# A change to a kernel

A Trainium2 kernel in raw Bass. Each change is traced through the code before it is run; then its result is given, and at the end why.

## The inputs

From the reference program:

~~~python
kernel_name = 'mk_gnn_resnorm_d2_gnn_r32_3a46ba'
~~~

The reference program's inputs, by name, type and shape:

~~~text
x: float32 [50000, 160]
src: int32 [25000]
dst: int32 [25000]
edge_attr_16: float32 [25000, 16]
edge_attr_4: float32 [25000, 4]
edge_attr_64: float32 [25000, 64]
node_vec1: float32 [50000, 1]
L0_gnn_lin1_ws: float32 [64, 64]
L0_gnn_lin1_wv: float32 [32, 32]
L0_gnn_fc_w1: float32 [64, 64]
L0_gnn_fc_w2: float32 [64, 224]
L0_gnn_sc_ws: float32 [64, 96]
L0_gnn_sc_wv: float32 [32, 32]
L0_gnn_lin2_ws: float32 [96, 96]
L0_gnn_lin2_wv: float32 [128, 32]
L1_gnn_Wfc1: float32 [16, 64]
L1_gnn_Wfc2: float32 [64, 192]
L1_gnn_Wsc0: float32 [64, 64]
L1_gnn_Wsc1: float32 [32, 32]
L1_gnn_Wl1_0: float32 [64, 64]
L1_gnn_Wl1_1: float32 [32, 32]
L1_gnn_Wl2_s: float32 [96, 64]
L1_gnn_Wl2_v: float32 [96, 32]
L1_gnn_Wa: float32 [96, 1]
~~~

## The kernel

This version passes the check below. Parts that the changes do not touch are left out, as marked.

~~~python
import math
import numpy as np
import concourse.bass as bass
from concourse import mybir
from contextlib import ExitStack
F32 = mybir.dt.float32
I32 = mybir.dt.int32
ALU = mybir.AluOpType
ACT = mybir.ActivationFunctionType
P = 128
N, E = 50000, 25000
S, V = 64, 32
D = S + 3 * V
M = S + 2 * V
PAIR = 2 * P
NP = -(-E // PAIR)
T = 4
GROUP = T * P
NG = -(-N // GROUP)
N_PAD = NG * GROUP
ROWS = N_PAD + PAIR
H = 64
EPS = 1e-5
WARM = [6, 6]
LAYERS = [
    dict(R=64, W=224, SO=96, SG=96, ROW=192, cross=True),
    dict(R=16, W=192, SO=65, SG=64, ROW=162, cross=False),
]
def wait_count(eng, sem, n):
    if not isinstance(n, int) or n > 0:
        eng.wait_ge(sem, n)
def run_stages(eng, base, count, depth, stages):
    assert (count - depth) % 4 == 0
    for k in range(base, base + depth):
        for lag, f in stages:
            if k - lag >= base:
                f(k - lag, k - lag - base, (k - lag) % 4)
    with eng.Fori(base + depth, base + count - 3, 4) as i:
        for r in range(4):
            for lag, f in stages:
                f(i + (r - lag), i + (r - lag - base), (base + depth + r - lag) % 4)
    for k in range(base + count, base + count + depth):
        for lag, f in stages:
            if k - lag < base + count:
                f(k - lag, k - lag - base, (k - lag) % 4)
def landed(j, turn, ring, per=16):
    return (j - turn) * (per // ring) + per
def stored(n, turn):
    return 16 * len(range(turn, n, 4))
def program(nc, A, out):
    ctx = ExitStack()
    with ctx:
        def sb(name, shape, dt=F32):
            return ctx.enter_context(nc.sbuf_tensor(name, shape, dt))
        def two(name, shape, dt=F32):
            return [sb(f"{name}{u}", shape, dt) for u in range(2)] * 2
        def four(name, shape, dt=F32):
            return [sb(f"{name}{u}", shape, dt) for u in range(4)]
        def sem(name):
            return ctx.enter_context(nc.semaphore(name))
        def sem2(name):
            return [sem(f"{name}{u}") for u in range(2)] * 2
        def sem4(name):
            return [sem(f"{name}{u}") for u in range(4)]
        def dram(name, shape):
            return nc.dram_tensor(name, shape, F32, kind="Internal").ap()
        x1_rows = dram("x1_rows", (N_PAD, D))
        table = [dram(f"table{l}", (ROWS, LAYERS[l]["ROW"])) for l in range(2)]
        ident = sb("ident", [P, P])
        fc1 = [sb("fc1_0", [P, 2 * H]), sb("fc1_1", [32, 2 * H])]
        fc2 = [sb(f"fc2_{l}", [P, LAYERS[l]["W"]]) for l in range(2)]
        lin1_m = [sb(f"lin1_m{l}", [M, M]) for l in range(2)]
        lin1_z = [sb(f"lin1_z{l}", [2 * V, 2 * V]) for l in range(2)]
        mapA = [sb(f"mapA{l}", [P, LAYERS[l]["SO"] + V]) for l in range(2)]
        mapB = [sb(f"mapB{l}", [P, 3 * V]) for l in range(2)]
        mapC = sb("mapC", [3 * V, 3 * V])
        self_m = [sb(f"self_m{l}", [M, LAYERS[l]["SG"] + 2 * V]) for l in range(2)]
        self_z = [sb(f"self_z{l}", [T * V, T * V]) for l in range(2)]
        zeros = sb("zeros", [P, 16 * 192])
# ... lines 80 to 87 left out
        row_all = sb("row_all", [P, NP * 2], I32)
        dst_f = sb("dst_f", [P, NP * 2])
        to_spare = sb("to_spare", [P, NP * 2])
        a_all = sb("a_all", [P, NG, T])
        src_i = four("src_i", [P, 2], I32)
        xg = four("xg", [P, 2, D + 1])
        attrT = four("attrT", [P, P])
        dst_row = four("dst_row", [P, PAIR], I32)
        xgT = two("xgT", [P, 3, P])
        xz = two("xz", [P, 2, V])
        hidT = two("hidT", [P, P])
        hs = two("hs", [P, 2, D + 2 * V])
        mid = two("mid", [P, 2, 352])
        midT = two("midT", [P, 6, P])
        msg = [two(f"msg{l}_", [P, 2, LAYERS[l]["ROW"]]) for l in range(2)]
        pe1 = two("pe1", [P, 2, 3 * V])
        same0 = two("same0", [P, P])
        same1 = two("same1", [P, PAIR])
        sums = two("sums", [P, 2, 192])
        row_i = two("row_i", [P, 2], I32)
        prod = two("prod", [P, 2, 3 * V])
        crossA = two("crossA", [P, 2, 3 * V])
        crossB = two("crossB", [P, 2, 3 * V])
        dot = two("dot", [P, 2, V])
        is_later = two("is_later", [P, 2])
        step = two("step", [P, 2])
# ... lines 114 to 130 left out
        ps = ctx.enter_context(nc.psum_tensor("ps", [P, 8 * 512], F32))
        def bank(b, n=512):
            return ps[:, b * 512:b * 512 + n]
# ... lines 134 to 149 left out
        s_w = sem("weights_loaded")
        s_all = sem("edge_arrays_loaded")
        s_fill = sem("weights_cleared")
# ... lines 153 to 155 left out
        s_zero = [sem(f"table{l}_zeroed") for l in range(2)]
        s_src = sem4("src_loaded")
        s_attr = sem4("attr_loaded")
        s_drow = sem4("dst_row_loaded")
        s_gather = sem4("rows_gathered")
        s_scat = sem2("sums_scattered")
        s_ptick = sem("pool_waited")
# ... lines 163 to 166 left out
        s_xgT = sem("xg_turned")
# ... lines 168 to 173 left out
        s_ea = sem("edge_attr_scaled")
# ... lines 175 to 189 left out
        s_stepd = sem("step_to_spare_row")
        s_row = sem("table_rows_ready")
        s_sum = sem("pair_summed")
        s_sumsb = sem("pair_sums_copied")
# ... lines 194 to 216 left out
        loads = []
        for l, (w1, w2, l1s, l1v, scs, scv) in enumerate([
                ("L0_gnn_fc_w1", "L0_gnn_fc_w2", "L0_gnn_lin1_ws", "L0_gnn_lin1_wv", "L0_gnn_sc_ws", "L0_gnn_sc_wv"),
                ("L1_gnn_Wfc1", "L1_gnn_Wfc2", "L1_gnn_Wl1_0", "L1_gnn_Wl1_1", "L1_gnn_Wsc0", "L1_gnn_Wsc1")]):
            R = LAYERS[l]["R"]
            for t in range(2):
                loads.append((fc1[l][t * R:(t + 1) * R, t * H:(t + 1) * H], A[w1]))
                loads.append((fc2[l][t * H:(t + 1) * H, :], A[w2]))
            SG = LAYERS[l]["SG"]
            loads.append((lin1_m[l][0:S, 0:S], A[l1s]))
            loads.append((self_m[l][0:S, 0:SG], A[scs]))
            for c in range(2):
                q = slice(S + c * V, S + (c + 1) * V)
                loads.append((lin1_m[l][q, q], A[l1v]))
                loads.append((self_m[l][q, SG + c * V:SG + (c + 1) * V], A[scv]))
            for t in range(T):
                q = slice(t * V, (t + 1) * V)
                loads.append((self_z[l][q, q], A[scv]))
                if t < 2:
                    loads.append((lin1_z[l][q, q], A[l1v]))
        ws, wv = A["L0_gnn_lin2_ws"], A["L0_gnn_lin2_wv"]
        loads.append((mapA[0][0:96, 0:96], ws))
        for c in range(3):
            loads.append((mapC[c * V:(c + 1) * V, c * V:(c + 1) * V], wv[96:128, :]))
        ws, wv1 = A["L1_gnn_Wl2_s"], A["L1_gnn_Wl2_v"]
        loads.append((mapA[1][0:96, 0:1], A["L1_gnn_Wa"]))
        loads.append((mapA[1][0:96, 1:65], ws))
        for l, w in ((0, wv), (1, wv1)):
            SO = LAYERS[l]["SO"]
            loads.append((mapA[l][96:128, SO:SO + V], w[64:96, :]))
            loads.append((mapB[l][0:32, 0:32], w[64:96, :]))
            loads.append((mapB[l][32:64, 32:64], w[64:96, :]))
            loads.append((mapB[l][64:128, 64:96], w[0:64, :]))
# ... lines 250 to 258 left out
        for l in range(2):
            SG = LAYERS[l]["SG"]
# ... lines 261 to 263 left out
        cleared = [fc1[0], fc1[1], *lin1_m, *lin1_z, *self_m, *self_z,
                   mapA[0], mapA[1], mapB[0], mapB[1], mapC]
        block = ctx.enter_context(nc.Block())
        @block.sync
        def _(sp):
            sp.dma_start(dst_all[:, :], A["dst_col"]).then_inc(s_all, 16)
            sp.dma_start(attr_all[:, :, :].rearrange("p a b -> p (a b)"), A["attr6"]).then_inc(s_all, 16)
            sp.dma_start(a_all[:, :, :].rearrange("p g t -> p (g t)"), A["a_node"]).then_inc(s_all, 16)
            sp.wait_ge(s_fill, 1)
            for dst, src in loads:
                sp.dma_start(dst, src).then_inc(s_w, 16)
            for l in range(2):
                base = l * NP
                def load_src(j, m, u):
                    wait_count(sp, s_gather[u], landed(j - 4, u, 4, 32))
                    sp.dma_start(src_i[u][:, :], A["src_col"][bass.ds(m, 1)].rearrange("a p t -> p (a t)")).then_inc(s_src[u], 16)
                def load_attr(j, m, u):
                    wait_count(sp, s_hid, j - 3)
                    R2 = 2 * LAYERS[l]["R"]
                    sp.dma_start(attrT[u][0:R2, :], A[f"attrT{l}"][bass.ds(m, 1)].rearrange("a k e -> k (a e)")).then_inc(s_attr[u], 16)
                def load_dst_row(j, m, u):
                    wait_count(sp, s_same, j - 3)
                    sp.dma_start(dst_row[u][:, :], A["dst_row"][bass.ds(m, 1), :].partition_broadcast(P)).then_inc(s_drow[u], 16)
                def clear_table1(j, m, u):
                    sp.dma_start(table[1][bass.ds(m * GROUP, GROUP), :].rearrange("(p t) c -> p (t c)", t=T),
                                 zeros[:, 0:T * LAYERS[1]["ROW"]]).then_inc(s_zero[1], 16)
                assert NP == NG
                run_stages(sp, base, NP, 10, [(0, load_src), (0, load_attr), (4, load_dst_row)] + [(4, clear_table1)] * (l == 0))
                W = LAYERS[l]["ROW"]
                def load_turned(g, m, u):
                    wait_count(sp, s_xb, g - 3)
                    sp.dma_start(xT[u][:, :], A["xT"][bass.ds(m, 1)].rearrange("a k n -> k (a n)")).then_inc(s_nxT[u], 16)
                    sp.dma_start(zT[u][:, :], A["zT"][bass.ds(m, 1)].rearrange("a k n -> k (a n)")).then_inc(s_nxT[u], 16)
                def load_x1(g, m, u):
                    wait_count(sp, s_z1, g - 3 - NG)
                    sp.sem_inc(s_sptick, 1)
                    sp.dma_start(x1g[u][:, :, :].rearrange("p t c -> p (t c)"),
                                 x1_rows[bass.ds(m * GROUP, GROUP), :].rearrange("(p t) c -> p (t c)", t=T)).then_inc(s_nxT[u], 32)
                def load_table(g, m, u):
                    if isinstance(m, int) and m == 0:
                        for v in range(2):
                            sp.wait_ge(s_scat[v], (l + 1) * NP * 16)
                    wait_count(sp, s_res, g - 3)
                    sp.sem_inc(s_sptick, 1)
                    sp.dma_start(tab[u][:, :, :].rearrange("p t c -> p (t c)")[:, 0:T * W],
                                 table[l][bass.ds(m * GROUP, GROUP), :].rearrange("(p t) c -> p (t c)", t=T)).then_inc(s_nx[u], 16)
                if l == 0:
                    run_stages(sp, 0, NG, 10, [(0, load_turned), (2, load_table)])
                    sp.dma_start(table[1][N_PAD:ROWS, :].rearrange("(p t) c -> p (t c)", p=P),
                                 zeros[:, 0:2 * LAYERS[1]["ROW"]]).then_inc(s_zero[1], 16)
                else:
                    for u in range(4):
                        sp.wait_ge(s_store[u], stored(NG, u))
                    run_stages(sp, NG, NG, 10, [(0, load_x1), (2, load_table)])
            for u in range(4):
                sp.wait_ge(s_store[u], stored(2 * NG, u))
        @block.gpsimd
        def _(pool):
# ... lines 322 to 332 left out
            for l in range(2):
                rows, width = (A["x_rows"], D + 1) if l == 0 else (x1_rows, D)
                def gather(j, m, u):
                    wait_count(pool, s_xgT, j - 3)
                    if l == 0:
                        wait_count(pool, s_ea, j - 3)
                    pool.wait_ge(s_src[u], landed(j, u, 4))
                    pool.sem_inc(s_ptick, 1)
                    for t in range(2):
                        pool.indirect_dma_start(
                            out=xg[u][:, t, 0:width], out_offset=None, in_=rows,
                            in_offset=bass.IndirectOffsetOnAxis(ap=src_i[u][:, t:t + 1], axis=0)).then_inc(s_gather[u], 16)
                def scatter(j, m, u):
                    wait_count(pool, s_sumsb, j + 1)
                    wait_count(pool, s_row, j + 1)
                    wait_count(pool, s_scat[(u + 1) % 2], landed(j - 1, (u + 1) % 2, 2, 32))
                    if isinstance(j, int) and j == l * NP:
                        pool.wait_ge(s_zero[l], 16 * (25 if l == 0 else NG + 1))
                    pool.sem_inc(s_ptick, 1)
                    W = LAYERS[l]["ROW"]
                    for t in range(2):
                        pool.indirect_dma_start(
                            out=table[l], out_offset=bass.IndirectOffsetOnAxis(ap=row_i[u][:, t:t + 1], axis=0),
                            in_=sums[u][:, t, 0:W], in_offset=None, compute_op=ALU.add).then_inc(s_scat[u], 16)
                if l == 1:
                    for u in range(4):
                        pool.wait_ge(s_store[u], stored(NG, u))
                run_stages(pool, l * NP, NP, 10, [(0, gather), (7, scatter)])
                def powers(g, m, u):
                    st = stats[u]
                    tt, ts = nc.gpsimd.tensor_tensor, nc.gpsimd.tensor_scalar
                    pool.wait_ge(s_bn, g + 1)
                    wait_count(pool, s_y, g - 3)
                    tt(mean2[:, :], st[:, :, 1], st[:, :, 4], ALU.add)
                    tt(apart[:, :], st[:, :, 1], st[:, :, 4], ALU.subtract)
                    tt(squares[:, :], st[:, :, 2], st[:, :, 5], ALU.add).then_inc(s_p1, 1)
                    pool.wait_ge(s_p1, g + 1)
                    tt(apart2[:, :], apart[:, :], apart[:, :], ALU.mult)
                    ts(neg_mean[:, :], mean2[:, :], -0.5, None, ALU.mult)
                    ts(var_in[:, :], squares[:, :], 1.0 / D, EPS, ALU.mult, ALU.add).then_inc(s_p2, 1)
                    pool.wait_ge(s_p2, g + 1)
                    tt(apart2[:, :], apart2[:, :], quarter[:, :], ALU.mult).then_inc(s_p3, 1)
                    pool.wait_ge(s_p3, g + 1)
                    tt(var_e[:, :], var_in[:, :], apart2[:, :], ALU.add).then_inc(s_p4, 1)
                    pool.wait_ge(s_p4, g + 1)
                    tt(rstd[u][:, :], var_e[:, :], minus_half[:, :], ALU.pow).then_inc(s_rstd, 1)
                    pool.wait_ge(s_rstd, g + 1)
                    tt(shift[u][:, :], neg_mean[:, :], rstd[u][:, :], ALU.mult).then_inc(s_shift, 1)
# ... lines 381 to 390 left out
                def scale_gates(g, m, u):
                    pool.wait_ge(s_gate, g + 1)
                    a = a_all[:, bass.ds(m, 1), :].rearrange("p g t -> p (g t)").unsqueeze(2).to_broadcast([P, T, 96])
                    nc.gpsimd.tensor_tensor(gate[u][:, :, :], gate[u][:, :, :], a, ALU.mult).then_inc(s_scgate, 1)
# ... lines 395 to 399 left out
        def _(pe):
# ... lines 401 to 403 left out
            for l in range(2):
                L = LAYERS[l]
                SO, R2 = L["SO"], 2 * L["R"]
                def turn_x(j, m, u):
                    pe.wait_ge(s_gather[u], landed(j, u, 4, 32))
                    pe.wait_ge(s_xz, j + 1)
                    wait_count(pe, s_xgTsb, j)
                    for t in range(2):
                        turn(xgT_ps[:, t, :], xg[u][:, t, 0:M], ident[:, :])
                    turn(xgT_ps[0:2 * V, 2, :], xz[u][:, :, :], ident[:, :]).then_inc(s_xgT, 1)
                def hidden(j, m, u):
                    pe.wait_ge(s_attr[u], landed(j, u, 4))
                    wait_count(pe, s_hidsb, j)
                    mm(hidT_ps, fc1[l][0:R2, :], attrT[u][0:R2, :], start=True, stop=True).then_inc(s_hid, 1)
                def first_map(j, m, u):
                    pe.wait_ge(s_xgTsb, j + 1)
                    wait_count(pe, s_hs, j)
                    pe.wait_ge(s_hidsb, j + 1)
                    for t in range(2):
                        mm(h_ps[:, t, 0:M], xgT[u][:, t, :], lin1_m[l][:, :], start=True, stop=True)
                    mm(h_ps[:, :, M:D], xgT[u][0:2 * V, 2, :], lin1_z[l][:, :], start=True, stop=True).then_inc(s_h, 1)
# ... lines 425 to 463 left out
                run_stages(pe, l * NP, NP, 10, [(1, first_map), (0, hidden), (1, edge_weights), (0, turn_x),
                                                (3, second_map), (2, turn_mid), (5, sum_pair)])
                def self_connection(o, z, u, w_m, w_z):
                    for t in range(T):
                        mm(o[:, t // 2, t % 2, 0:z], xT[u][:, t * P:(t + 1) * P], w_m[:, :], start=True, stop=True)
                    for b in range(2):
                        last = mm(o[:, b, :, z:z + V], zT[u][:, :], w_z[:, b * 2 * V:(b + 1) * 2 * V], start=True, stop=True)
                    last.then_inc(s_np, 1)
                def nodes0(g, m, u):
                    pe.wait_ge(s_nxT[u], landed(g, u, 4, 32))
                    wait_count(pe, s_added, g - 1)
                    self_connection(n0_ps[u], 160, u, self_m[0], self_z[0])
# ... lines 476 to 499 left out
        def _(act):
            copy = nc.scalar.copy
            act.wait_ge(s_w, 16 * len(loads))
            W0 = LAYERS[0]["ROW"]
            for k in range(25):
                n = min(2048, ROWS - k * 2048)
                act.dma_start(table[0][k * 2048:k * 2048 + n, :].rearrange("(p r) c -> p (r c)", p=P),
                              zeros[:, 0:n // P * W0]).then_inc(s_zero[0], 16)
            for l in range(2):
                L = LAYERS[l]
                SO, W = L["SO"], L["ROW"]
# ... lines 511 to 521 left out
                def copy_z(j, m, u):
                    act.wait_ge(s_gather[u], landed(j, u, 4, 32))
                    wait_count(act, s_xgT, j - 1)
                    copy(xz[u][:, :, :], xg[u][:, :, M:D]).then_inc(s_xz, 1)
                def copy_xT(j, m, u):
                    act.wait_ge(s_xgT, j + 1)
                    wait_count(act, s_h, j - 1)
                    copy(xgT[u][:, 0:2, :], xgT_ps[:, 0:2, :])
                    copy(xgT[u][0:2 * V, 2, :], xgT_ps[0:2 * V, 2, :]).then_inc(s_xgTsb, 1)
# ... lines 531 to 541 left out
                def copy_sums(j, m, u):
                    act.wait_ge(s_sum, j + 1)
                    wait_count(act, s_scat[u], landed(j - 2, u % 2, 2, 32))
                    copy(sums[u][:, :, 0:W], sum_ps[l][:, :, :]).then_inc(s_sumsb, 1)
                run_stages(act, l * NP, NP, 10, [(0, copy_z), (1, copy_h), (0, hidden_act), (0, copy_xT),
                                                 (3, copy_message), (2, copy_midT), (5, copy_sums)])
                def gates(g, m, u):
                    act.wait_ge(s_added, g + 1)
                    wait_count(act, s_f, g - 1)
                    for t in range(T):
                        a = a_all[:, bass.ds(m, 1), t:t + 1].rearrange("p g t -> p (g t)")
                        last = nc.scalar.activation(gate[u][:, t, :], tab[u][:, t, 0:96], ACT.Sigmoid, scale=a)
                    last.then_inc(s_gate, 1)
# ... lines 555 to 578 left out
        def _(dve):
            tt, stt = nc.vector.tensor_tensor, nc.vector.scalar_tensor_tensor
            for w in cleared:
                nc.vector.memset(w[:, :], 0.0)
            for u in range(2):
                nc.vector.memset(msg[1][u][:, :, 161:162], 1.0)
            nc.vector.memset(zeros[:, :], 0.0).then_inc(s_fill, 1)
            dve.wait_ge(s_w, 16 * len(loads))
            dve.wait_ge(s_fill, 1)
# ... lines 588 to 596 left out
            def planes(ap):
                return ap.rearrange("p t (i c) -> p t i c", c=V)
            for l in range(2):
                L = LAYERS[l]
                SO = L["SO"]
                def scale_attr(j, m, u):
                    dve.wait_ge(s_gather[u], landed(j, u, 4, 32))
                    at = bass.ds(m * 2, 2)
                    a = xg[u][:, :, D:D + 1].to_broadcast([P, 2, 6])
                    tt(ea_all[:, at, :], attr_all[:, at, :], a, ALU.mult).then_inc(s_ea, 1)
# ... lines 607 to 613 left out
                    def comp(k):
                        return ea_all[:, bass.ds(m * 2, 2), k:k + 3].unsqueeze(3).to_broadcast([P, 2, 3, V])
                    def e0(t):
                        return ea_all[:, bass.ds(m * 2 + t, 1), 0:1].rearrange("p a b -> p (a b)")
# ... lines 618 to 648 left out
                def message_sum(j, m, u):
                    dve.wait_ge(s_pe1, j + 1)
                    tt(msg[l][u][:, :, SO:SO + 3 * V], pe1[u][:, :, :], o_ps[l][:, :, SO:SO + 3 * V], ALU.add).then_inc(s_mv, 1)
                def compare(j, m, u):
                    dve.wait_ge(s_drow[u], landed(j, u, 4))
                    wait_count(dve, s_sum, j - 1)
                    def dst(t):
                        return dst_f[:, bass.ds(m * 2 + t, 1)]
                    nc.vector.tensor_scalar(same0[u][:, :], dst_row[u][:, 0:P], dst(0), None, ALU.is_equal)
                    nc.vector.tensor_scalar(same1[u][:, :], dst_row[u][:, :], dst(1), None, ALU.is_equal).then_inc(s_same, 1)
# ... lines 659 to 666 left out
                def step_rows(j, m, u):
                    dve.wait_ge(s_later, j + 1)
                    tt(step[u][:, :], is_later[u][:, :], to_spare[:, bass.ds(m * 2, 2)], ALU.mult).then_inc(s_stepd, 1)
                def choose_rows(j, m, u):
                    wait_count(dve, s_scat[u], landed(j - 2, u % 2, 2, 32))
                    at = bass.ds(m * 2, 2)
                    if l == 0:
                        dve.wait_ge(s_stepd, j + 1)
                        tt(row_i[u][:, :], step[u][:, :], dst_f[:, at], ALU.add)
                        tt(row_all[:, at], step[u][:, :], dst_f[:, at], ALU.add).then_inc(s_row, 1)
                    else:
                        nc.vector.tensor_copy(row_i[u][:, :], row_all[:, at]).then_inc(s_row, 1)
                if l == 0:
                    run_stages(dve, 0, NP, 10, [
                        (4, message_vectors), (0, scale_attr), (4, compare), (4, message_sum), (4, mark_later),
                        (1, products), (4, step_rows), (5, choose_rows)])
                else:
                    run_stages(dve, NP, NP, 10, [
                        (4, message_vectors), (4, compare), (4, message_sum), (1, products), (5, choose_rows)])
                def add_table(g, m, u):
                    dve.wait_ge(s_np, g + 1)
                    dve.wait_ge(s_nx[u], landed(g, u, 4))
                    t4 = tab[u][:, :, :].rearrange("p (b t) c -> p b t c", b=2)
                    tt(t4, n0_ps[u], t4, ALU.add).then_inc(s_added, 1)
# ... lines 691 to 708 left out
                    def self_connection(t):
                        a = a_all[:, bass.ds(m, 1), t:t + 1].rearrange("p g t -> p (g t)")
                        return stt(res[u][:, t, :], n1_ps[u][:, t // 2, t % 2, :], a, x1g[u][:, t, :], ALU.mult, ALU.add)
# ... lines 712 to 733 left out
_WEIGHTS = [
    "L0_gnn_lin1_ws", "L0_gnn_lin1_wv", "L0_gnn_fc_w1", "L0_gnn_fc_w2", "L0_gnn_sc_ws", "L0_gnn_sc_wv",
    "L0_gnn_lin2_ws", "L0_gnn_lin2_wv", "L1_gnn_Wfc1", "L1_gnn_Wfc2", "L1_gnn_Wsc0", "L1_gnn_Wsc1",
    "L1_gnn_Wl1_0", "L1_gnn_Wl1_1", "L1_gnn_Wl2_s", "L1_gnn_Wl2_v", "L1_gnn_Wa"]
def kernel(**inputs):
    import concourse.bacc as bacc
    from concourse.bass_utils import run_bass_kernel_spmd
    g = {k: np.asarray(v) for k, v in inputs.items()}
    x, a = g["x"], g["node_vec1"]
    planar = np.concatenate([x[:, :S], x[:, S:].reshape(N, V, 3).transpose(0, 2, 1).reshape(N, 3 * V)], 1)
    padded = np.zeros((N_PAD, D), x.dtype)
    padded[:N] = planar
    turned = padded.reshape(NG, P, T, D).transpose(0, 3, 2, 1).reshape(NG, D, GROUP)
    a_node = np.zeros(N_PAD, a.dtype)
    a_node[:N] = a[:, 0]
    def edges(v, fill=0):
        p = np.full((NP * PAIR,) + v.shape[1:], fill, v.dtype)
        p[:E] = v
        return p.reshape((NP, 2, P) + v.shape[1:])
    src, dst = edges(g["src"]), edges(g["dst"], N)
    attr = edges(g["edge_attr_4"])[..., [0, 1, 2, 3, 1, 2]]
    arrays = {
        "x_rows": np.concatenate([planar, a], 1),
        "xT": turned[:, :M], "zT": turned[:, M:].reshape(NG, V, T, P).transpose(0, 2, 1, 3).reshape(NG, T * V, P),
        "a_node": a_node.reshape(NG, P, T).transpose(1, 0, 2).reshape(P, NG * T),
        "src_col": src.transpose(0, 2, 1),
        "dst_col": dst.transpose(2, 0, 1).reshape(P, NP * 2),
        "dst_row": dst.reshape(NP, PAIR),
        "attr6": attr.transpose(2, 0, 1, 3).reshape(P, NP * 12),
        "attrT0": edges(g["edge_attr_64"]).transpose(0, 1, 3, 2).reshape(NP, 128, P),
        "attrT1": edges(g["edge_attr_16"]).transpose(0, 1, 3, 2).reshape(NP, 32, P),
        **{k: g[k] for k in _WEIGHTS},
    }
    arrays = {f"in_{k}": np.ascontiguousarray(v) for k, v in arrays.items()}
    nc = bacc.Bacc("TRN2", target_bir_lowering=False, num_devices=1)
    aps = {k[3:]: nc.dram_tensor(k, v.shape, mybir.dt.from_np(v.dtype), kind="ExternalInput").ap()
           for k, v in arrays.items()}
    out = nc.dram_tensor("out_rows", (N_PAD, D), F32, kind="ExternalOutput").ap()
    program(nc, aps, out)
    r = run_bass_kernel_spmd(nc, [arrays], core_ids=[0]).results[0]["out_rows"]
    r = np.asarray(r)[:N]
    return np.concatenate([r[:, :S], r[:, S:].reshape(N, 3, V).transpose(0, 2, 1).reshape(N, 3 * V)], 1)
~~~

## The check

Each version is built for the chip and then run in the instruction-level simulator with its race detector on. The run must end, and the outputs must be finite and agree with the reference within bounds. A version can fail by a data race, a semaphore race, a deadlock, NaN or inf, wrong values, a read of memory that it has not written, or a refusal by the build. The simulator fills memory that was never written with NaN and refuses most reads of bytes that still belong to an earlier tile.

## Change 1, to the kernel above

~~~diff
--- before.py
+++ after.py
@@ -26,27 +26,37 @@
     dict(R=64, W=224, SO=96, SG=96, ROW=192, cross=True),
     dict(R=16, W=192, SO=65, SG=64, ROW=162, cross=False),
 ]
+PACK = [("fc1_0", 2 * H), ("fc1_1", 2 * H), ("fc2_0", 224), ("fc2_1", 192),
+        ("lin1_m0", M), ("lin1_m1", M), ("lin1_z0", 2 * V), ("lin1_z1", 2 * V),
+        ("mapA0", 128), ("mapA1", 97), ("mapB0", 96), ("mapB1", 96), ("mapC", 96),
+        ("self_m0", 160), ("self_m1", 128), ("self_z0", 128), ("self_z1", 128)]
+PLACE, at_ = {}, 0
+for name_, cols_ in PACK:
+    PLACE[name_] = slice(at_, at_ + cols_)
+    at_ += cols_
+PACKED = at_
 def wait_count(eng, sem, n):
     if not isinstance(n, int) or n > 0:
         eng.wait_ge(sem, n)
-def run_stages(eng, base, count, depth, stages):
-    assert (count - depth) % 4 == 0
+def run_stages(eng, base, count, depth, stages, unroll=4):
+    assert (count - depth) % unroll == 0
     for k in range(base, base + depth):
         for lag, f in stages:
             if k - lag >= base:
-                f(k - lag, k - lag - base, (k - lag) % 4)
-    with eng.Fori(base + depth, base + count - 3, 4) as i:
-        for r in range(4):
+                f(k - lag, k - lag - base, (k - lag) % unroll)
+    with eng.Fori(base + depth, base + count - unroll + 1, unroll) as i:
+        for r in range(unroll):
             for lag, f in stages:
-                f(i + (r - lag), i + (r - lag - base), (base + depth + r - lag) % 4)
+                f(i + (r - lag), i + (r - lag - base), (base + depth + r - lag) % unroll)
     for k in range(base + count, base + count + depth):
         for lag, f in stages:
             if k - lag < base + count:
-                f(k - lag, k - lag - base, (k - lag) % 4)
+                f(k - lag, k - lag - base, (k - lag) % unroll)
 def landed(j, turn, ring, per=16):
     return (j - turn) * (per // ring) + per
-def stored(n, turn):
-    return 16 * len(range(turn, n, 4))
+def stored(n, turn, per=16):
+    return per * len(range(turn, n, 4))
+RING = 8
 def program(nc, A, out):
     ctx = ExitStack()
     with ctx:
@@ -56,10 +66,12 @@
             return [sb(f"{name}{u}", shape, dt) for u in range(2)] * 2
         def four(name, shape, dt=F32):
             return [sb(f"{name}{u}", shape, dt) for u in range(4)]
+        def edge2(name, shape, dt=F32):
+            return [sb(f"{name}{u}", shape, dt) for u in range(2)] * (RING // 2)
+        def edge4(name, shape, dt=F32):
+            return [sb(f"{name}{u}", shape, dt) for u in range(4)] * (RING // 4)
         def sem(name):
             return ctx.enter_context(nc.semaphore(name))
-        def sem2(name):
-            return [sem(f"{name}{u}") for u in range(2)] * 2
         def sem4(name):
             return [sem(f"{name}{u}") for u in range(4)]
         def dram(name, shape):
@@ -67,15 +79,18 @@
         x1_rows = dram("x1_rows", (N_PAD, D))
         table = [dram(f"table{l}", (ROWS, LAYERS[l]["ROW"])) for l in range(2)]
         ident = sb("ident", [P, P])
-        fc1 = [sb("fc1_0", [P, 2 * H]), sb("fc1_1", [32, 2 * H])]
-        fc2 = [sb(f"fc2_{l}", [P, LAYERS[l]["W"]]) for l in range(2)]
-        lin1_m = [sb(f"lin1_m{l}", [M, M]) for l in range(2)]
-        lin1_z = [sb(f"lin1_z{l}", [2 * V, 2 * V]) for l in range(2)]
-        mapA = [sb(f"mapA{l}", [P, LAYERS[l]["SO"] + V]) for l in range(2)]
-        mapB = [sb(f"mapB{l}", [P, 3 * V]) for l in range(2)]
-        mapC = sb("mapC", [3 * V, 3 * V])
-        self_m = [sb(f"self_m{l}", [M, LAYERS[l]["SG"] + 2 * V]) for l in range(2)]
-        self_z = [sb(f"self_z{l}", [T * V, T * V]) for l in range(2)]
+        weights = sb("weights", [P, PACKED])
+        def packed(name, rows=P):
+            return weights[0:rows, PLACE[name]]
+        fc1 = [packed("fc1_0"), packed("fc1_1", 32)]
+        fc2 = [packed(f"fc2_{l}") for l in range(2)]
+        lin1_m = [packed(f"lin1_m{l}") for l in range(2)]
+        lin1_z = [packed(f"lin1_z{l}", 2 * V) for l in range(2)]
+        mapA = [packed(f"mapA{l}") for l in range(2)]
+        mapB = [packed(f"mapB{l}") for l in range(2)]
+        mapC = packed("mapC", 3 * V)
+        self_m = [packed(f"self_m{l}") for l in range(2)]
+        self_z = [packed(f"self_z{l}") for l in range(2)]
         zeros = sb("zeros", [P, 16 * 192])
         earlier = sb("earlier", [P, PAIR])
         spare_row = sb("spare_row", [P, NP, 2])
@@ -89,28 +104,27 @@
         dst_f = sb("dst_f", [P, NP * 2])
         to_spare = sb("to_spare", [P, NP * 2])
         a_all = sb("a_all", [P, NG, T])
-        src_i = four("src_i", [P, 2], I32)
-        xg = four("xg", [P, 2, D + 1])
-        attrT = four("attrT", [P, P])
-        dst_row = four("dst_row", [P, PAIR], I32)
-        xgT = two("xgT", [P, 3, P])
-        xz = two("xz", [P, 2, V])
-        hidT = two("hidT", [P, P])
-        hs = two("hs", [P, 2, D + 2 * V])
-        mid = two("mid", [P, 2, 352])
-        midT = two("midT", [P, 6, P])
-        msg = [two(f"msg{l}_", [P, 2, LAYERS[l]["ROW"]]) for l in range(2)]
-        pe1 = two("pe1", [P, 2, 3 * V])
-        same0 = two("same0", [P, P])
-        same1 = two("same1", [P, PAIR])
-        sums = two("sums", [P, 2, 192])
-        row_i = two("row_i", [P, 2], I32)
-        prod = two("prod", [P, 2, 3 * V])
-        crossA = two("crossA", [P, 2, 3 * V])
-        crossB = two("crossB", [P, 2, 3 * V])
-        dot = two("dot", [P, 2, V])
-        is_later = two("is_later", [P, 2])
-        step = two("step", [P, 2])
+        src_all = sb("src_all", [P, NP * 2], I32)
+        xg = [sb(f"xg{u}", [P, 2, D + 1]) for u in range(RING)]
+        attrT = edge4("attrT", [P, P])
+        dst_row = edge4("dst_row", [P, PAIR], I32)
+        xgT = edge2("xgT", [P, 3, P])
+        xz = edge2("xz", [P, 2, V])
+        hidT = edge2("hidT", [P, P])
+        hs = edge2("hs", [P, 2, D + 2 * V])
+        mid = edge2("mid", [P, 2, 352])
+        midT = edge2("midT", [P, 6, P])
+        msg = [edge2(f"msg{l}_", [P, 2, LAYERS[l]["ROW"]]) for l in range(2)]
+        pe1 = edge2("pe1", [P, 2, 3 * V])
+        same0 = edge4("same0", [P, P])
+        same1 = edge4("same1", [P, PAIR])
+        sums = edge4("sums", [P, 2, 192])
+        prod = edge2("prod", [P, 2, 3 * V])
+        crossA = edge2("crossA", [P, 2, 3 * V])
+        crossB = edge2("crossB", [P, 2, 3 * V])
+        dot = edge2("dot", [P, 2, V])
+        is_later = edge2("is_later", [P, 2])
+        step = edge2("step", [P, 2])
         junk = sb("junk", [P, 3 * P])
         xT = four("xT", [M, GROUP])
         zT = four("zT", [T * V, P])
@@ -154,12 +168,11 @@
         s_pconst = sem("pool_constants_made")
         s_step = sem("constants_step")
         s_zero = [sem(f"table{l}_zeroed") for l in range(2)]
-        s_src = sem4("src_loaded")
-        s_attr = sem4("attr_loaded")
-        s_drow = sem4("dst_row_loaded")
-        s_gather = sem4("rows_gathered")
-        s_scat = sem2("sums_scattered")
-        s_ptick = sem("pool_waited")
+        s_src = sem("src_loaded")
+        s_attr = sem4("attr_loaded") * 2
+        s_drow = sem4("dst_row_loaded") * 2
+        s_gather = [sem(f"rows_gathered{u}") for u in range(RING)]
+        s_scat = sem4("sums_scattered")
         s_sptick = sem("sp_waited")
         s_atick = sem("act_waited")
         s_dtick = sem("dve_waited")
@@ -214,39 +227,6 @@
         s_q3 = sem("count_step3")
         s_q4 = sem("count_step4")
         s_q5 = sem("factor_ready")
-        loads = []
-        for l, (w1, w2, l1s, l1v, scs, scv) in enumerate([
-                ("L0_gnn_fc_w1", "L0_gnn_fc_w2", "L0_gnn_lin1_ws", "L0_gnn_lin1_wv", "L0_gnn_sc_ws", "L0_gnn_sc_wv"),
-                ("L1_gnn_Wfc1", "L1_gnn_Wfc2", "L1_gnn_Wl1_0", "L1_gnn_Wl1_1", "L1_gnn_Wsc0", "L1_gnn_Wsc1")]):
-            R = LAYERS[l]["R"]
-            for t in range(2):
-                loads.append((fc1[l][t * R:(t + 1) * R, t * H:(t + 1) * H], A[w1]))
-                loads.append((fc2[l][t * H:(t + 1) * H, :], A[w2]))
-            SG = LAYERS[l]["SG"]
-            loads.append((lin1_m[l][0:S, 0:S], A[l1s]))
-            loads.append((self_m[l][0:S, 0:SG], A[scs]))
-            for c in range(2):
-                q = slice(S + c * V, S + (c + 1) * V)
-                loads.append((lin1_m[l][q, q], A[l1v]))
-                loads.append((self_m[l][q, SG + c * V:SG + (c + 1) * V], A[scv]))
-            for t in range(T):
-                q = slice(t * V, (t + 1) * V)
-                loads.append((self_z[l][q, q], A[scv]))
-                if t < 2:
-                    loads.append((lin1_z[l][q, q], A[l1v]))
-        ws, wv = A["L0_gnn_lin2_ws"], A["L0_gnn_lin2_wv"]
-        loads.append((mapA[0][0:96, 0:96], ws))
-        for c in range(3):
-            loads.append((mapC[c * V:(c + 1) * V, c * V:(c + 1) * V], wv[96:128, :]))
-        ws, wv1 = A["L1_gnn_Wl2_s"], A["L1_gnn_Wl2_v"]
-        loads.append((mapA[1][0:96, 0:1], A["L1_gnn_Wa"]))
-        loads.append((mapA[1][0:96, 1:65], ws))
-        for l, w in ((0, wv), (1, wv1)):
-            SO = LAYERS[l]["SO"]
-            loads.append((mapA[l][96:128, SO:SO + V], w[64:96, :]))
-            loads.append((mapB[l][0:32, 0:32], w[64:96, :]))
-            loads.append((mapB[l][32:64, 32:64], w[64:96, :]))
-            loads.append((mapB[l][64:128, 64:96], w[0:64, :]))
         i96 = 1 / math.sqrt(96.0)
         scales = [
             (fc1[0][:, :], 1 / 8), (fc1[1][:, :], 1 / 4),
@@ -261,22 +241,16 @@
             v32 = 1 / math.sqrt(32.0)
             scales += [(lin1_m[l][:, 0:S], 1 / 8), (lin1_m[l][:, S:M], v32), (lin1_z[l][:, :], v32),
                        (self_m[l][:, 0:SG], 1 / 8), (self_m[l][:, SG:SG + 2 * V], v32), (self_z[l][:, :], v32)]
-        cleared = [fc1[0], fc1[1], *lin1_m, *lin1_z, *self_m, *self_z,
-                   mapA[0], mapA[1], mapB[0], mapB[1], mapC]
         block = ctx.enter_context(nc.Block())
         @block.sync
         def _(sp):
+            sp.dma_start(src_all[:, :], A["src_col"]).then_inc(s_src, 16)
+            sp.dma_start(weights[:, :], A["weights"]).then_inc(s_w, 16)
             sp.dma_start(dst_all[:, :], A["dst_col"]).then_inc(s_all, 16)
             sp.dma_start(attr_all[:, :, :].rearrange("p a b -> p (a b)"), A["attr6"]).then_inc(s_all, 16)
             sp.dma_start(a_all[:, :, :].rearrange("p g t -> p (g t)"), A["a_node"]).then_inc(s_all, 16)
-            sp.wait_ge(s_fill, 1)
-            for dst, src in loads:
-                sp.dma_start(dst, src).then_inc(s_w, 16)
             for l in range(2):
                 base = l * NP
-                def load_src(j, m, u):
-                    wait_count(sp, s_gather[u], landed(j - 4, u, 4, 32))
-                    sp.dma_start(src_i[u][:, :], A["src_col"][bass.ds(m, 1)].rearrange("a p t -> p (a t)")).then_inc(s_src[u], 16)
                 def load_attr(j, m, u):
                     wait_count(sp, s_hid, j - 3)
                     R2 = 2 * LAYERS[l]["R"]
@@ -284,11 +258,19 @@
                 def load_dst_row(j, m, u):
                     wait_count(sp, s_same, j - 3)
                     sp.dma_start(dst_row[u][:, :], A["dst_row"][bass.ds(m, 1), :].partition_broadcast(P)).then_inc(s_drow[u], 16)
+                def clear_table0(j, m, u):
+                    if isinstance(m, int) and m == 3:
+                        sp.wait_ge(s_fill, 1)
+                        W0 = LAYERS[0]["ROW"]
+                        for k in range(25):
+                            n = min(2048, ROWS - k * 2048)
+                            sp.dma_start(table[0][k * 2048:k * 2048 + n, :].rearrange("(p r) c -> p (r c)", p=P),
+                                         zeros[:, 0:n // P * W0]).then_inc(s_zero[0], 16)
                 def clear_table1(j, m, u):
                     sp.dma_start(table[1][bass.ds(m * GROUP, GROUP), :].rearrange("(p t) c -> p (t c)", t=T),
                                  zeros[:, 0:T * LAYERS[1]["ROW"]]).then_inc(s_zero[1], 16)
                 assert NP == NG
-                run_stages(sp, base, NP, 10, [(0, load_src), (0, load_attr), (4, load_dst_row)] + [(4, clear_table1)] * (l == 0))
+                run_stages(sp, base, NP, 10, [(0, load_attr), (0, load_dst_row)] + [(0, clear_table0), (4, clear_table1)] * (l == 0), RING)
                 W = LAYERS[l]["ROW"]
                 def load_turned(g, m, u):
                     wait_count(sp, s_xb, g - 3)
@@ -301,8 +283,8 @@
                                  x1_rows[bass.ds(m * GROUP, GROUP), :].rearrange("(p t) c -> p (t c)", t=T)).then_inc(s_nxT[u], 32)
                 def load_table(g, m, u):
                     if isinstance(m, int) and m == 0:
-                        for v in range(2):
-                            sp.wait_ge(s_scat[v], (l + 1) * NP * 16)
+                        for v in range(4):
+                            sp.wait_ge(s_scat[v], stored((l + 1) * NP, v, 32))
                     wait_count(sp, s_res, g - 3)
                     sp.sem_inc(s_sptick, 1)
                     sp.dma_start(tab[u][:, :, :].rearrange("p t c -> p (t c)")[:, 0:T * W],
@@ -332,32 +314,39 @@
             nc.gpsimd.tensor_copy(spare_row[:, :, :], spare_i[:, :, :]).then_inc(s_pconst, 1)
             for l in range(2):
                 rows, width = (A["x_rows"], D + 1) if l == 0 else (x1_rows, D)
-                def gather(j, m, u):
-                    wait_count(pool, s_xgT, j - 3)
+                def gather(j):
+                    wait_count(pool, s_xgT, j - RING + 1)
                     if l == 0:
-                        wait_count(pool, s_ea, j - 3)
-                    pool.wait_ge(s_src[u], landed(j, u, 4))
-                    pool.sem_inc(s_ptick, 1)
+                        wait_count(pool, s_ea, j - RING + 1)
                     for t in range(2):
+                        at = (j - l * NP) * 2 + t
                         pool.indirect_dma_start(
-                            out=xg[u][:, t, 0:width], out_offset=None, in_=rows,
-                            in_offset=bass.IndirectOffsetOnAxis(ap=src_i[u][:, t:t + 1], axis=0)).then_inc(s_gather[u], 16)
-                def scatter(j, m, u):
-                    wait_count(pool, s_sumsb, j + 1)
-                    wait_count(pool, s_row, j + 1)
-                    wait_count(pool, s_scat[(u + 1) % 2], landed(j - 1, (u + 1) % 2, 2, 32))
-                    if isinstance(j, int) and j == l * NP:
+                            out=xg[j % RING][:, t, 0:width], out_offset=None, in_=rows,
+                            in_offset=bass.IndirectOffsetOnAxis(ap=src_all[:, at:at + 1], axis=0)).then_inc(s_gather[j % RING], 16)
+                def scatter(j):
+                    pool.wait_ge(s_sumsb, j + 1)
+                    if l == 0:
+                        pool.wait_ge(s_row, j + 1)
+                    if j > 0:
+                        pool.wait_ge(s_scat[(j - 1) % 4], landed(j - 1, (j - 1) % 4, 4, 32))
+                    if j == l * NP:
                         pool.wait_ge(s_zero[l], 16 * (25 if l == 0 else NG + 1))
-                    pool.sem_inc(s_ptick, 1)
                     W = LAYERS[l]["ROW"]
                     for t in range(2):
+                        at = (j - l * NP) * 2 + t
                         pool.indirect_dma_start(
-                            out=table[l], out_offset=bass.IndirectOffsetOnAxis(ap=row_i[u][:, t:t + 1], axis=0),
-                            in_=sums[u][:, t, 0:W], in_offset=None, compute_op=ALU.add).then_inc(s_scat[u], 16)
-                if l == 1:
+                            out=table[l], out_offset=bass.IndirectOffsetOnAxis(ap=row_all[:, at:at + 1], axis=0),
+                            in_=sums[j % 4][:, t, 0:W], in_offset=None, compute_op=ALU.add).then_inc(s_scat[j % 4], 16)
+                if l == 0:
+                    pool.wait_ge(s_src, 16)
+                else:
                     for u in range(4):
                         pool.wait_ge(s_store[u], stored(NG, u))
-                run_stages(pool, l * NP, NP, 10, [(0, gather), (7, scatter)])
+                for k in range(l * NP, (l + 1) * NP + RING):
+                    if k < (l + 1) * NP:
+                        gather(k)
+                    if k - RING >= l * NP:
+                        scatter(k - RING)
                 def powers(g, m, u):
                     st = stats[u]
                     tt, ts = nc.gpsimd.tensor_tensor, nc.gpsimd.tensor_scalar
@@ -405,14 +394,14 @@
                 L = LAYERS[l]
                 SO, R2 = L["SO"], 2 * L["R"]
                 def turn_x(j, m, u):
-                    pe.wait_ge(s_gather[u], landed(j, u, 4, 32))
+                    pe.wait_ge(s_gather[u], landed(j, u, RING, 32))
                     pe.wait_ge(s_xz, j + 1)
                     wait_count(pe, s_xgTsb, j)
                     for t in range(2):
                         turn(xgT_ps[:, t, :], xg[u][:, t, 0:M], ident[:, :])
                     turn(xgT_ps[0:2 * V, 2, :], xz[u][:, :, :], ident[:, :]).then_inc(s_xgT, 1)
                 def hidden(j, m, u):
-                    pe.wait_ge(s_attr[u], landed(j, u, 4))
+                    pe.wait_ge(s_attr[u], landed(j, u % 4, 4))
                     wait_count(pe, s_hidsb, j)
                     mm(hidT_ps, fc1[l][0:R2, :], attrT[u][0:R2, :], start=True, stop=True).then_inc(s_hid, 1)
                 def first_map(j, m, u):
@@ -462,7 +451,7 @@
                 if l == 1:
                     pe.wait_ge(s_res, NG)
                 run_stages(pe, l * NP, NP, 10, [(1, first_map), (0, hidden), (1, edge_weights), (0, turn_x),
-                                                (3, second_map), (2, turn_mid), (5, sum_pair)])
+                                                (3, second_map), (2, turn_mid), (5, sum_pair)], RING)
                 def self_connection(o, z, u, w_m, w_z):
                     for t in range(T):
                         mm(o[:, t // 2, t % 2, 0:z], xT[u][:, t * P:(t + 1) * P], w_m[:, :], start=True, stop=True)
@@ -499,12 +488,6 @@
         @block.scalar
         def _(act):
             copy = nc.scalar.copy
-            act.wait_ge(s_w, 16 * len(loads))
-            W0 = LAYERS[0]["ROW"]
-            for k in range(25):
-                n = min(2048, ROWS - k * 2048)
-                act.dma_start(table[0][k * 2048:k * 2048 + n, :].rearrange("(p r) c -> p (r c)", p=P),
-                              zeros[:, 0:n // P * W0]).then_inc(s_zero[0], 16)
             for l in range(2):
                 L = LAYERS[l]
                 SO, W = L["SO"], L["ROW"]
@@ -520,7 +503,7 @@
                     wait_count(act, s_wd, j - 1)
                     nc.scalar.activation(hidT[u][:, :], hidT_ps, ACT.Silu).then_inc(s_hidsb, 1)
                 def copy_z(j, m, u):
-                    act.wait_ge(s_gather[u], landed(j, u, 4, 32))
+                    act.wait_ge(s_gather[u], landed(j, u, RING, 32))
                     wait_count(act, s_xgT, j - 1)
                     copy(xz[u][:, :, :], xg[u][:, :, M:D]).then_inc(s_xz, 1)
                 def copy_xT(j, m, u):
@@ -541,10 +524,10 @@
                     last.then_inc(s_midTsb, 1)
                 def copy_sums(j, m, u):
                     act.wait_ge(s_sum, j + 1)
-                    wait_count(act, s_scat[u], landed(j - 2, u % 2, 2, 32))
+                    wait_count(act, s_scat[u % 4], landed(j - 4, u % 4, 4, 32))
                     copy(sums[u][:, :, 0:W], sum_ps[l][:, :, :]).then_inc(s_sumsb, 1)
                 run_stages(act, l * NP, NP, 10, [(0, copy_z), (1, copy_h), (0, hidden_act), (0, copy_xT),
-                                                 (3, copy_message), (2, copy_midT), (5, copy_sums)])
+                                                 (3, copy_message), (2, copy_midT), (5, copy_sums)], RING)
                 def gates(g, m, u):
                     act.wait_ge(s_added, g + 1)
                     wait_count(act, s_f, g - 1)
@@ -578,13 +561,10 @@
         @block.vector
         def _(dve):
             tt, stt = nc.vector.tensor_tensor, nc.vector.scalar_tensor_tensor
-            for w in cleared:
-                nc.vector.memset(w[:, :], 0.0)
+            nc.vector.memset(zeros[:, :], 0.0).then_inc(s_fill, 1)
             for u in range(2):
                 nc.vector.memset(msg[1][u][:, :, 161:162], 1.0)
-            nc.vector.memset(zeros[:, :], 0.0).then_inc(s_fill, 1)
-            dve.wait_ge(s_w, 16 * len(loads))
-            dve.wait_ge(s_fill, 1)
+            dve.wait_ge(s_w, 16)
             for w, f in scales:
                 last = nc.vector.tensor_scalar(w, w, f, None, ALU.mult)
             last.then_inc(s_scaled, 1)
@@ -600,7 +580,7 @@
                 L = LAYERS[l]
                 SO = L["SO"]
                 def scale_attr(j, m, u):
-                    dve.wait_ge(s_gather[u], landed(j, u, 4, 32))
+                    dve.wait_ge(s_gather[u], landed(j, u, RING, 32))
                     at = bass.ds(m * 2, 2)
                     a = xg[u][:, :, D:D + 1].to_broadcast([P, 2, 6])
                     tt(ea_all[:, at, :], attr_all[:, at, :], a, ALU.mult).then_inc(s_ea, 1)
@@ -650,8 +630,8 @@
                     dve.wait_ge(s_pe1, j + 1)
                     tt(msg[l][u][:, :, SO:SO + 3 * V], pe1[u][:, :, :], o_ps[l][:, :, SO:SO + 3 * V], ALU.add).then_inc(s_mv, 1)
                 def compare(j, m, u):
-                    dve.wait_ge(s_drow[u], landed(j, u, 4))
-                    wait_count(dve, s_sum, j - 1)
+                    dve.wait_ge(s_drow[u], landed(j, u % 4, 4))
+                    wait_count(dve, s_sum, j - 3)
                     def dst(t):
                         return dst_f[:, bass.ds(m * 2 + t, 1)]
                     nc.vector.tensor_scalar(same0[u][:, :], dst_row[u][:, 0:P], dst(0), None, ALU.is_equal)
@@ -668,21 +648,16 @@
                     dve.wait_ge(s_later, j + 1)
                     tt(step[u][:, :], is_later[u][:, :], to_spare[:, bass.ds(m * 2, 2)], ALU.mult).then_inc(s_stepd, 1)
                 def choose_rows(j, m, u):
-                    wait_count(dve, s_scat[u], landed(j - 2, u % 2, 2, 32))
+                    dve.wait_ge(s_stepd, j + 1)
                     at = bass.ds(m * 2, 2)
-                    if l == 0:
-                        dve.wait_ge(s_stepd, j + 1)
-                        tt(row_i[u][:, :], step[u][:, :], dst_f[:, at], ALU.add)
-                        tt(row_all[:, at], step[u][:, :], dst_f[:, at], ALU.add).then_inc(s_row, 1)
-                    else:
-                        nc.vector.tensor_copy(row_i[u][:, :], row_all[:, at]).then_inc(s_row, 1)
+                    tt(row_all[:, at], step[u][:, :], dst_f[:, at], ALU.add).then_inc(s_row, 1)
                 if l == 0:
                     run_stages(dve, 0, NP, 10, [
-                        (4, message_vectors), (0, scale_attr), (4, compare), (4, message_sum), (4, mark_later),
-                        (1, products), (4, step_rows), (5, choose_rows)])
+                        (4, message_vectors), (0, scale_attr), (2, compare), (4, message_sum), (2, mark_later),
+                        (1, products), (2, step_rows), (3, choose_rows)], RING)
                 else:
                     run_stages(dve, NP, NP, 10, [
-                        (4, message_vectors), (4, compare), (4, message_sum), (1, products), (5, choose_rows)])
+                        (4, message_vectors), (2, compare), (4, message_sum), (1, products)], RING)
                 def add_table(g, m, u):
                     dve.wait_ge(s_np, g + 1)
                     dve.wait_ge(s_nx[u], landed(g, u, 4))
@@ -731,10 +706,36 @@
                     run_stages(dve, 0, NG, 6, [(2, gated0), (0, add_table), (2, residual0), (3, stats_of)])
                 else:
                     run_stages(dve, NG, NG, 6, [(0, residual1), (1, stats_of), (0, table_row1)])
-_WEIGHTS = [
-    "L0_gnn_lin1_ws", "L0_gnn_lin1_wv", "L0_gnn_fc_w1", "L0_gnn_fc_w2", "L0_gnn_sc_ws", "L0_gnn_sc_wv",
-    "L0_gnn_lin2_ws", "L0_gnn_lin2_wv", "L1_gnn_Wfc1", "L1_gnn_Wfc2", "L1_gnn_Wsc0", "L1_gnn_Wsc1",
-    "L1_gnn_Wl1_0", "L1_gnn_Wl1_1", "L1_gnn_Wl2_s", "L1_gnn_Wl2_v", "L1_gnn_Wa"]
+def weights_of(g):
+    w = np.zeros((P, PACKED), np.float32)
+    def put(name, row, col, block):
+        at = PLACE[name].start + col
+        w[row:row + block.shape[0], at:at + block.shape[1]] = block
+    for l, (w1, w2, l1s, l1v, scs, scv) in enumerate([
+            ("L0_gnn_fc_w1", "L0_gnn_fc_w2", "L0_gnn_lin1_ws", "L0_gnn_lin1_wv", "L0_gnn_sc_ws", "L0_gnn_sc_wv"),
+            ("L1_gnn_Wfc1", "L1_gnn_Wfc2", "L1_gnn_Wl1_0", "L1_gnn_Wl1_1", "L1_gnn_Wsc0", "L1_gnn_Wsc1")]):
+        R, SG, SO = LAYERS[l]["R"], LAYERS[l]["SG"], LAYERS[l]["SO"]
+        for t in range(2):
+            put(f"fc1_{l}", t * R, t * H, g[w1])
+            put(f"fc2_{l}", t * H, 0, g[w2])
+        put(f"lin1_m{l}", 0, 0, g[l1s])
+        put(f"self_m{l}", 0, 0, g[scs])
+        for c in range(2):
+            put(f"lin1_m{l}", S + c * V, S + c * V, g[l1v])
+            put(f"self_m{l}", S + c * V, SG + c * V, g[scv])
+            put(f"lin1_z{l}", c * V, c * V, g[l1v])
+        for t in range(T):
+            put(f"self_z{l}", t * V, t * V, g[scv])
+        wv = g["L1_gnn_Wl2_v" if l else "L0_gnn_lin2_wv"]
+        put(f"mapA{l}", 96, SO, wv[64:96])
+        for row, block in ((0, wv[64:96]), (32, wv[64:96]), (64, wv[0:64])):
+            put(f"mapB{l}", row, min(row, 64), block)
+    put("mapA0", 0, 0, g["L0_gnn_lin2_ws"])
+    put("mapA1", 0, 0, g["L1_gnn_Wa"])
+    put("mapA1", 0, 1, g["L1_gnn_Wl2_s"])
+    for c in range(3):
+        put("mapC", c * V, c * V, g["L0_gnn_lin2_wv"][96:128])
+    return w
 def kernel(**inputs):
     import concourse.bacc as bacc
     from concourse.bass_utils import run_bass_kernel_spmd
@@ -756,13 +757,13 @@
         "x_rows": np.concatenate([planar, a], 1),
         "xT": turned[:, :M], "zT": turned[:, M:].reshape(NG, V, T, P).transpose(0, 2, 1, 3).reshape(NG, T * V, P),
         "a_node": a_node.reshape(NG, P, T).transpose(1, 0, 2).reshape(P, NG * T),
-        "src_col": src.transpose(0, 2, 1),
+        "src_col": src.transpose(2, 0, 1).reshape(P, NP * 2),
+        "weights": weights_of(g),
         "dst_col": dst.transpose(2, 0, 1).reshape(P, NP * 2),
         "dst_row": dst.reshape(NP, PAIR),
         "attr6": attr.transpose(2, 0, 1, 3).reshape(P, NP * 12),
         "attrT0": edges(g["edge_attr_64"]).transpose(0, 1, 3, 2).reshape(NP, 128, P),
         "attrT1": edges(g["edge_attr_16"]).transpose(0, 1, 3, 2).reshape(NP, 32, P),
-        **{k: g[k] for k in _WEIGHTS},
     }
     arrays = {f"in_{k}": np.ascontiguousarray(v) for k, v in arrays.items()}
     nc = bacc.Bacc("TRN2", target_bir_lowering=False, num_devices=1)
~~~

### Trace

1. Hunks in order.
- Header: `PACK`, `PLACE`, `PACKED`; `run_stages` gains `unroll`; `stored` gains `per`; `RING = 8`.
- Helpers: `edge2`, `edge4` added, `sem2` removed. The weight tensors become slices of one `weights` tensor.
- Edge buffers: `src_i` becomes `src_all`, `xg` has 8 slots, `same0`, `same1`, `sums` have 4, `row_i` goes.
- Semaphores: `s_src` single, `s_attr` and `s_drow` four listed twice, `s_gather` 8, `s_scat` 4, `s_ptick` gone.
- `loads` and `cleared` removed; host-side `weights_of` builds the array.
- SP: two new loads, `load_dst_row` at lag 0, table 0 cleared in `clear_table0`, new `s_scat` totals.
- Pool: gather and scatter fully unrolled, scatter 8 behind.
- PE, ACT, DVE edge loops use `RING`; ACT loses its opening; DVE drops memsets and reorders stages.
- Host: `src_col` layout, `weights`.

2. Loop arithmetic. NP = ceil(25000/256) = 98 and NG = ceil(50000/512) = 98. `(count - depth) % unroll` is 88 % 8 = 0. The loop runs 10, 18, ..., 90 because the bound is 91, so the last body covers 90 to 97. The static slot `(base + depth + r - lag) % 8` equals j % 8, since i moves by 8. For layer 1, base 98: j = 108 gives 108 % 8 = 4 in both forms. Node loops keep unroll 4 with bound base+95, as before.

3. `landed` values. Gather: `landed(j, u, RING, 32)` is (j-u)*4+32; j = 10, u = 2 gives 64, the second use of slot 2. j = 98 gives 96*4+32 = 416 = 13*32; slot 2 has served 2, 10, ..., 98, thirteen gathers. Attributes: `landed(j, u % 4, 4)` at j = 13, u = 5 gives 12*4+16 = 64, the fourth of 1, 5, 9, 13. Both agree.

4. Is an `xg` slot rewritten while still read? `wait_count(pool, s_xgT, j - RING + 1)` demands turn j-8 done. `turn_x` waits `s_xz, j + 1`, so the ACT read in `copy_z` is done too. The DVE read is held by `s_ea` in layer 0. Gathers 98 to 105 overwrite slots of 90 to 97 with no `s_ea` wait, but Pool first waits for `s_store` of all layer-0 groups, and those stores follow DVE node work issued after `scale_attr(97)`. Closed. Each `s_gather` increment also follows the previous waiters on the same semaphore, so no wait can be met by a mixture.

5. `src_all`: one DMA with 16 on `s_src`; Pool does `pool.wait_ge(s_src, 16)` before the first gather. Host `src.transpose(2, 0, 1).reshape(P, NP * 2)` puts edge column m*2+t at `at = (j - l * NP) * 2 + t`. Layer 1 restarts at 0. Matches.

6. Scatter indices: `row_all[:, at:at + 1]` is written by `choose_rows`, which increments `s_row`; Pool waits j+1 in layer 0. Layer 1 drops the wait, but scatter 97 already waited 98, so every column is written. `row_i` had needed a reuse wait on `s_scat`; `row_all` is never overwritten, so dropping it costs nothing.

7. `sums` ring of four. `copy_sums` waits `landed(j - 4, u % 4, 4, 32)`: j = 3 gives (3-4-3)*8+32 = 0, skipped; j = 4 gives 32, scatter 0; j = 98 gives (94-2)*8+32 = 768 = 24*32, scatters 2 to 94. Pool chains with `s_scat[(j - 1) % 4]`, so only one accumulation is in flight; the Trainium skill warns that accumulating DMAs to the same bytes need exactly that wait. The two halves t = 0 and t = 1 of one pair still run unordered; rows repeated in them go to spare rows through `step` (`mark_later` is left out and unchanged).

8. Totals for `load_table`: `stored(98, v, 32)` is 800 for v = 0, 1 and 768 for v = 2, 3, matching j % 4. For 196 it is 49*32 = 1568 each. Layer-1 scatters follow `s_store`, which follows `load_table`, so the first wait is not met by later increments.

9. Clearing. `clear_table0` acts only at m == 3 as an int, once, in the prologue. It waits `s_fill`, now on the zeros memset, the first DVE instruction. 25 DMAs give 400, which scatter 0 awaits; the last chunk has 50432-49152 = 1280 rows, ten per partition. `clear_table1` begins at k = 4, later on SP than that wait, so it reads written zeros. Table 1's tail and the 16*99 count are unchanged.

10. `same0`, `same1`: compare j writes slot j % 4 after `s_sum >= j - 3`, so `sum_pair(j-4)` is done. `dst_row` reload j waits `s_same >= j - 3`, compare j-4. Both hold for four slots. `step` with two slots: in trip k `step_rows(k-2)` writes the other slot from the one `choose_rows(k-3)` reads, and the overwrite comes in trip k+1 behind the wait on `s_later`, which `mark_later(k-1)` raises after that read.

11. Can the new lags deadlock? DVE trip k: `compare(k-2)` needs `dst_row` from SP trip k-2 and `sum_pair(k-6)`, in PE trip k-1. PE trip k-1 needs `message_sum(k-6)`, DVE trip k-2, and attributes k-1. SP trip k-1 reaches attributes after `load_dst_row(k-2)`, which needs compare k-6, DVE trip k-4. `products(k-1)` may need PE trip k and attributes k, whose predecessor needs compare k-5, DVE trip k-3. Pool step k gathers k after scatter k-9, needing `copy_sums(k-9)` in ACT trip k-4 and `choose_rows(k-9)` in DVE trip k-6. ACT trip k's `copy_sums(k-5)` needs scatter k-9, issued in Pool step k-1. Every edge points back. No cycle in the printed waits.

12. Packed weights. Columns sum to 2113, 8452 bytes per partition, the same widths as the old tensors. The whole tensor is loaded, zeros included, and DVE waits `s_w, 16` before scaling. `weights_of` against `loads`: mapA0 has 96x96 at 0 and `wv[64:96]` at row 96, column 96; mapA1 has `Wa` at column 0, `Wl2_s` at 1, the vector block at 65, width 97; mapB blocks at (0,0), (32,32), (64,64); mapC three diagonal blocks; `lin1_z` two, `self_z` four. All match. Slices start at partition 0 as the old tensors did, so operands stay legal.

13. Removed waits. ACT's `s_w` wait served only its clearing DMAs. `msg[1]` memsets come after the `s_fill` increment, but later DVE increments, such as `s_scaled` and `s_mv`, follow them in the strict FIFO queue before PE reads `msg`. `dve.wait_ge(s_fill, 1)` had guarded memset-written weights; there are no memset weights now.

14. `s_ptick` removal: does anything wait on it? The printed code only increments it. Pool waits are now integers directly ahead of the DMAs. Whether the tick mattered to the builder is not printed, and the Trainium skill does not say.

15. Space: growth is 7200 for `xg`, 1024+2048 for `same`, 3072 for `sums`, and about 740 net for indices, some 14 KB. The total cannot be formed as declarations are left out; printed tensors come to roughly 117 KB of about 208 KiB. Semaphores rise by two.

16. Forecast: no printed line yields a fault. The riskiest access is the unsynchronised layer-1 read of `row_all`, closed by `pool.wait_ge(s_row, j + 1)` reaching 98 in layer 0. Residual doubt lies in the removed ticks, the unprinted stages now indexed to 7, and space. A pass is expected.

Verdict before the run: it passes the check (chance of passing: 75 in 100).

### Result

The version passed the check. It also gave the right result on a Trainium2 chip.

## Why change 1 passed

A near version deadlocked:

~~~text
DeadlockException: Deadlock detected!
simulate(): machine quiescent with 13 timeline(s) still parked — deadlock:
  Core 0: PE waits for PL, PL waits for PE.
  The program has branches, so an instruction said to be still to come may never run.
  Core 0: PE is stuck at I-4548 (EventSemaphore, just before kernel.py:401): rows_gathered0 (Sem117) is 32 and must be >= 256. PL I-870 (DMACopy, kernel.py:323) would add 16, but comes 2 instructions after I-867, where PL is stuck; 47 more instructions would add to it.
  Core 0: PL is stuck at I-867 (EventSemaphore, just before kernel.py:323): xg_turned (Sem133) is 0 and must be >= 1. PE I-4551 (Matmult, kernel.py:402) would 
~~~

From that version to this one:

~~~diff
--- before.py
+++ after.py
@@ -395,5 +395,5 @@
                 SO, R2 = L["SO"], 2 * L["R"]
                 def turn_x(j, m, u):
-                    pe.wait_ge(s_gather[u], landed(j, u, RING, 32 * RING))
+                    pe.wait_ge(s_gather[u], landed(j, u, RING, 32))
                     pe.wait_ge(s_xz, j + 1)
                     wait_count(pe, s_xgTsb, j)
@@ -504,5 +504,5 @@
                     nc.scalar.activation(hidT[u][:, :], hidT_ps, ACT.Silu).then_inc(s_hidsb, 1)
                 def copy_z(j, m, u):
-                    act.wait_ge(s_gather[u], landed(j, u, RING, 32 * RING))
+                    act.wait_ge(s_gather[u], landed(j, u, RING, 32))
                     wait_count(act, s_xgT, j - 1)
                     copy(xz[u][:, :, :], xg[u][:, :, M:D]).then_inc(s_xz, 1)
@@ -581,5 +581,5 @@
                 SO = L["SO"]
                 def scale_attr(j, m, u):
-                    dve.wait_ge(s_gather[u], landed(j, u, RING, 32 * RING))
+                    dve.wait_ge(s_gather[u], landed(j, u, RING, 32))
                     at = bass.ds(m * 2, 2)
                     a = xg[u][:, :, D:D + 1].to_broadcast([P, 2, 6])
~~~

The change could most easily have broken at the regrown gather ring, where the wait values must match what each slot's semaphore receives. A gather sends two DMAs, `for t in range(2)`, each adding 16, so one use of a slot adds 32. `landed` returns `(j - turn) * (per // ring) + per`. With `RING` and 32, turn 0 asks 32 and turn 8 asks 64; turn 98, slot 2, asks 416, the thirteenth 32. Three waits must agree on this: `turn_x`, `copy_z` and `scale_attr`.

The near version passed `32 * RING`, 256, so turn 0 asked 256. The message fits: PE sits on `rows_gathered0`, which is 32 and must be 256. Only another gather into slot 0 can add to it. Gather 8 is that gather, and it waits `wait_count(pool, s_xgT, j - RING + 1)`, which is 1. `xg_turned` is 0 because `turn_x` has not run. PE and Pool wait on each other. The message names PE and Pool only; that ACT and DVE park on the same value is likely, since their lines differ the same way.

The deciding rule comes from the code: `per` is what one use of a slot adds, and `landed` already divides it by the ring. The passing version ran clean in the simulator and on the chip.

The trace in hindsight. Step 3 decided it: its 64 and 416 are the values that the near version's 256 breaks. Step 11's conclusion that every edge points back also holds for the passing version, though it rested on the left-out `products` and `sum_pair`.

Step 15 is false in three figures. "7200 for `xg`" is 5152: four more slots of 2*161*4 = 1288 bytes. "some 14 KB" of growth is then 12,032 bytes. "roughly 117 KB" for the printed tensors recounts to about 101 KB.

Step 7's "only one accumulation is in flight" is false: each scatter issues two, as its next sentence admits. Its remark on spare rows rested on the left-out `mark_later`.

The result settles the doubts about the removed `s_ptick` increments, stage slots up to 7, and space.

To carry over. When a buffer ring is lengthened, recompute every wait on its semaphore for turn 0 and for the first reuse, from what one use of a slot adds. Then check that the consumer's wait does not need the next producer where that producer needs that same consumer to have run.
